# First hand-synchronised adaLN block: LayerNorm modulation, 16-head causal attention with split-bf16 scores, gated output projection and MoE feed-forward, looped over batches on five engines

A Trainium2 kernel in raw Bass, reviewed for correctness before it was run.

## The reference

~~~python
import numpy as np
import jax
import jax.numpy as jnp
def _softmax(x, axis=-1):
    return jax.nn.softmax(x, axis=axis)
def _gelu(x):
    return jax.nn.gelu(x, approximate=True)
def _silu(x):
    return jax.nn.silu(x)
def _sigmoid(x):
    return jax.nn.sigmoid(x)
def _layernorm(x, axis=-1, eps=1e-05):
    m = jnp.mean(x, axis=axis, keepdims=True)
    v = jnp.var(x, axis=axis, keepdims=True)
    return (x - m) / jnp.sqrt(v + eps)
def _scatter_add(tgt, idx, src, axis=0):
    return tgt.at[idx].add(src)
def _segment_sum(src, seg, n):
    return jax.ops.segment_sum(src, seg, n)
kernel_name = 'mk_adaln_d1_jaxref_r4_1bcd97'
def setup_inputs(seed: int=0):
    np.random.seed(seed)
    _w = jnp.asarray
    def _L0_attn_setup():
        import jax, jax.numpy as jnp
        import numpy as np
        B, T, K, H = (2, 512, 256, 16)
        key = jax.random.key(seed)
        ks = jax.random.split(key, 9)
        sc = 0.02
        return {'x': jax.random.normal(ks[0], (B, T, K), dtype=jnp.float32), 'Wq_w': jax.random.normal(ks[1], (K, K), dtype=jnp.float32) * sc, 'Wq_b': jax.random.normal(ks[2], (K,), dtype=jnp.float32) * sc, 'Wk_w': jax.random.normal(ks[3], (K, K), dtype=jnp.float32) * sc, 'Wk_b': jax.random.normal(ks[4], (K,), dtype=jnp.float32) * sc, 'Wv_w': jax.random.normal(ks[5], (K, K), dtype=jnp.float32) * sc, 'Wv_b': jax.random.normal(ks[6], (K,), dtype=jnp.float32) * sc, 'Wo_w': jax.random.normal(ks[7], (K, K), dtype=jnp.float32) * sc, 'Wo_b': jax.random.normal(ks[8], (K,), dtype=jnp.float32) * sc}
    _L0_attn_in = _L0_attn_setup()
    def _L0_ffn_setup():
        import jax, jax.numpy as jnp
        import numpy as np
        E = 8
        K = 2
        D = 256
        B, N = (4, 1024)
        DC = 128
        key = jax.random.key(seed)
        ks = jax.random.split(key, 6)
        x = jax.random.normal(ks[0], (B, N, D), jnp.float32)
        cond = jax.random.normal(ks[1], (B, N, DC), jnp.float32)
        mask = jnp.ones((B, N), jnp.float32)
        W_shared = jax.random.normal(ks[2], (D, D), jnp.float32) * 0.02
        W_expert = jax.random.normal(ks[3], (D, D), jnp.float32) * 0.02
        W_gate = jax.random.normal(ks[4], (D, E - 1), jnp.float32) * 0.02
        bias = jnp.zeros((D,), jnp.float32)
        return dict(x=x, cond=cond, mask=mask, W_shared=W_shared, W_expert=W_expert, W_gate=W_gate, bias=bias)
    _L0_ffn_in = _L0_ffn_setup()
    _L0_c = _w((lambda *s: np.random.randn(*s).astype(np.float32) * 0.05)(4, 256))
    _L0_wmod = _w((lambda *s: np.random.randn(*s).astype(np.float32) * 0.05)(256, 6 * 256) * 256 ** (-0.5))
    _d = {'L0_attn_x': _L0_attn_in['x'], 'L0_attn_Wq_w': _L0_attn_in['Wq_w'], 'L0_attn_Wq_b': _L0_attn_in['Wq_b'], 'L0_attn_Wk_w': _L0_attn_in['Wk_w'], 'L0_attn_Wk_b': _L0_attn_in['Wk_b'], 'L0_attn_Wv_w': _L0_attn_in['Wv_w'], 'L0_attn_Wv_b': _L0_attn_in['Wv_b'], 'L0_attn_Wo_w': _L0_attn_in['Wo_w'], 'L0_attn_Wo_b': _L0_attn_in['Wo_b'], 'L0_ffn_cond': _L0_ffn_in['cond'], 'L0_ffn_mask': _L0_ffn_in['mask'], 'L0_ffn_W_shared': _L0_ffn_in['W_shared'], 'L0_ffn_W_expert': _L0_ffn_in['W_expert'], 'L0_ffn_W_gate': _L0_ffn_in['W_gate'], 'L0_ffn_bias': _L0_ffn_in['bias'], 'L0_c': _L0_c, 'L0_wmod': _L0_wmod}
    _x0 = _d['L0_attn_x']
    _d['L0_attn_x'] = jax.random.normal(jax.random.fold_in(jax.random.key(seed), 1), (4, 1024, 256), dtype=_x0.dtype)
    del _x0
    return _d
def reference(L0_attn_x, L0_attn_Wq_w, L0_attn_Wq_b, L0_attn_Wk_w, L0_attn_Wk_b, L0_attn_Wv_w, L0_attn_Wv_b, L0_attn_Wo_w, L0_attn_Wo_b, L0_ffn_cond, L0_ffn_mask, L0_ffn_W_shared, L0_ffn_W_expert, L0_ffn_W_gate, L0_ffn_bias, L0_c, L0_wmod):
    def _L0_attn_ref(x, Wq_w, Wq_b, Wk_w, Wk_b, Wv_w, Wv_b, Wo_w, Wo_b):
        import jax, jax.numpy as jnp
        import numpy as np
        B, T, K, H = (2, 512, 256, 16)
        b, t, k = x.shape
        h = H
        s = k // h
        q = x @ Wq_w.T + Wq_b
        kk = x @ Wk_w.T + Wk_b
        v = x @ Wv_w.T + Wv_b
        q = q.reshape(b, t, h, s).transpose(0, 2, 1, 3)
        kk = kk.reshape(b, t, h, s).transpose(0, 2, 1, 3)
        v = v.reshape(b, t, h, s).transpose(0, 2, 1, 3)
        dot = jnp.einsum('bhqd,bhkd->bhqk', q, kk)
        causal = jnp.tril(jnp.ones((t, t), dtype=bool))
        dot = jnp.where(causal, dot, -jnp.inf)
        dot = dot / jnp.sqrt(jnp.asarray(k, dot.dtype))
        attn = jax.nn.softmax(dot, axis=-1)
        out = jnp.einsum('bhqk,bhkd->bhqd', attn, v)
        out = out.transpose(0, 2, 1, 3).reshape(b, t, k)
        return out @ Wo_w.T + Wo_b
    def _L0_ffn_ref(x, cond, mask, W_shared, W_expert, W_gate, bias):
        import jax, jax.numpy as jnp
        import numpy as np
        E = 8
        K = 2
        D = 256
        B, N = (4, 1024)
        DC = 128
        b, n, d = x.shape
        T = b * n
        xf = x.reshape(T, d)
        scores = jax.nn.softmax(xf @ W_gate, axis=-1)
        expert_weights, _ = jax.lax.top_k(scores, K)
        expert_weights = expert_weights / expert_weights.sum(-1, keepdims=True)
        expert_indices = (jnp.arange(T * K) % E).reshape(T, K)
        te = expert_indices.reshape(-1)
        w = expert_weights.reshape(-1)
        capacity = K * T // E
        order = jnp.argsort(te, stable=True)
        sorted_e = te[order]
        hist = jnp.bincount(te, length=E)
        starts = jnp.concatenate([jnp.zeros((1,), hist.dtype), jnp.cumsum(hist)[:-1]])
        pos = jnp.arange(T * K) - starts[sorted_e]
        valid = pos < capacity
        dest = jnp.where(valid, sorted_e * capacity + pos, E * capacity)
        tok = order // K
        gathered = jnp.zeros((E * capacity + 1, d), x.dtype).at[dest].set(xf[tok])
        gathered = gathered[:-1]
        y = gathered @ W_expert.T
        contrib = w[order][:, None] * y[jnp.minimum(dest, E * capacity - 1)]
        moe_out = jnp.zeros((T, d), x.dtype).at[tok].add(jnp.where(valid[:, None], contrib, 0.0))
        shared = xf @ W_shared.T
        out = (shared + moe_out + bias).reshape(b, n, d)
        return out
    x = L0_attn_x
    mod = (_silu(L0_c) @ L0_wmod).reshape(L0_c.shape[0], 6, 1, -1)
    sa, ca, ga, sb, cb, gb = (mod[:, 0], mod[:, 1], mod[:, 2], mod[:, 3], mod[:, 4], mod[:, 5])
    ga = (2 * (ga >= 0) - 1) * jnp.maximum(jnp.abs(ga), 0.25)
    gb = (2 * (gb >= 0) - 1) * jnp.maximum(jnp.abs(gb), 0.25)
    h = _layernorm(x, axis=-1) * (1 + ca) + sa
    x = x + ga * _L0_attn_ref(h, L0_attn_Wq_w, L0_attn_Wq_b, L0_attn_Wk_w, L0_attn_Wk_b, L0_attn_Wv_w, L0_attn_Wv_b, L0_attn_Wo_w, L0_attn_Wo_b)
    h = _layernorm(x, axis=-1) * (1 + cb) + sb
    x = x + gb * _L0_ffn_ref(h, L0_ffn_cond, L0_ffn_mask, L0_ffn_W_shared, L0_ffn_W_expert, L0_ffn_W_gate, L0_ffn_bias)
    return x
_drawn_inputs = setup_inputs
def setup_inputs(seed=0):
    import zlib
    import numpy as np
    out = dict(_drawn_inputs(seed))
    spreads = {'L0_ffn_bias': (0.0, 0.31)}
    factors = {'L0_attn_Wq_w': 8.0,
     'L0_attn_Wq_b': 8.0,
     'L0_attn_Wk_w': 8.0,
     'L0_attn_Wk_b': 8.0,
     'L0_attn_Wv_w': 8.0,
     'L0_attn_Wv_b': 8.0,
     'L0_attn_Wo_w': 8.0,
     'L0_attn_Wo_b': 8.0,
     'L0_ffn_W_gate': 8.0}
    for name, (base, spread) in spreads.items():
        noise = np.random.default_rng([zlib.crc32(name.encode()), seed]).standard_normal(out[name].shape)
        drawn = base * np.exp(spread * noise) if base else spread * noise
        out[name] = jnp.asarray(drawn.astype(out[name].dtype))
    for name, factor in factors.items():
        out[name] = (out[name] * factor).astype(out[name].dtype)
    return out
~~~

## The kernel

A first version; none has passed the check yet.

The kernel computes the whole adaLN block for four batches in raw Bass, with one instruction stream per engine and explicit semaphores. Queries and keys are split into three bf16 parts and stacked into 96 contraction rows, so bf16 matmuls keep near-fp32 scores. Three further rows carry the negated row maximum into the transposed score matmul. The gates are folded into the output weights and biases once per batch. The MoE collapses to one expert matmul scaled by the sum of the two normalised top weights.

~~~python
from contextlib import ExitStack
import concourse.bass as bass
from concourse import mybir
from concourse.alu_op_type import AluOpType as ALU
ACT = mybir.ActivationFunctionType
AX = mybir.AxisListType
F32 = mybir.dt.float32
BF16 = mybir.dt.bfloat16
P = 128
B, T, D = 4, 1024, 256
H, DH = 16, 16
NB = T // P
KT = D // P
CH = 512
NC = T // CH
HG = 4
NG = H // HG
E_GATE = 7
LN_EPS = 1e-5
GATE_FLOOR = 0.25
SCORE_SCALE = 1.0 / D ** 0.5
MASKED = -3.0e38
Q_PARTS = (0, 0, 1, 1, 0, 2)
K_PARTS = (0, 1, 0, 1, 2, 0)
ROWS = DH * len(Q_PARTS)
MROWS = 3
MOD_SA, MOD_CA, MOD_GA, MOD_SB, MOD_CB, MOD_GB = range(6)
def max_tiles():
    tiles = []
    for i in range(NB):
        for half in range(2):
            keys = min((i + 1) * P - half * CH, CH)
            if keys <= 0:
                continue
            heads = max(n for n in (1, 2, 4) if n * keys <= CH)
            for h in range(0, HG, heads):
                tiles.append((i, half, h, heads, half * CH, keys))
    return tiles
def units():
    out = []
    for c in range(NC):
        for j in range((c + 1) * CH // P):
            first = max(c * CH, j * P)
            out.append((c, j, first, (c + 1) * CH - first, j * P >= c * CH))
    return out
MAX_TILES = max_tiles()
UNITS = units()
NMT, NU = len(MAX_TILES), len(UNITS)
NEXP = 2 * NU
NDIAG = sum(u[4] for u in UNITS)
NP_BUF = 3
CHUNK_END = [sum(u[0] <= c for u in UNITS) for c in range(NC)]
def schedule():
    cost = [t[3] * t[5] for t in MAX_TILES]
    widths = [u[3] for u in UNITS]
    out, done, n = [], 0, 0
    for u in range(NU):
        share = sum(cost) * sum(widths[:u + 1]) / sum(widths[:NU - 2])
        while n < NMT and done < share:
            done += cost[n]
            n += 1
        out.append(n)
    return out
SCHEDULE = schedule()
def adaln_block(nc, x, wq_t, wk_t, wv_t, wo_t, ws_t, we_t, wgate, bq, bk, bv, bo, bf, c_t, wmod, out):
    with ExitStack() as ctx:
        def sb(name, shape, dt=F32):
            return ctx.enter_context(nc.sbuf_tensor(name, shape, dt))
        def pb(name, shape, dt=F32):
            return ctx.enter_context(nc.psum_tensor(name, shape, dt))
        def sem(name):
            return ctx.enter_context(nc.semaphore(name))
        wq = sb("wq", [P, KT, D])
        wk = sb("wk", [P, KT, D])
        wv = sb("wv", [P, KT, D])
        wo = sb("wo", [P, KT, D])
        wse = sb("wse", [P, KT, 2 * D])
        wg = sb("wg", [P, KT, E_GATE])
        wo_g = sb("wo_g", [P, KT, D])
        wse_g = sb("wse_g", [P, KT, 2 * D])
        bqk = sb("bqk", [P, 2, KT])
        bv_bc = sb("bv_bc", [P, D])
        bob_bc = sb("bob_bc", [P, 2, D])
        gate_bc = sb("gate_bc", [P, B, 2, D])
        gbias = sb("gbias", [P, 2, D])
        modc = sb("modc", [P, 6, KT, B])
        ct = sb("ct", [P, KT, B])
        ect = sb("ect", [P, KT, B])
        silu = sb("silu", [P, KT, B])
        grow = sb("grow", [B, 2 * D])
        sel = sb("sel", [B, B, P])
        ident = sb("ident", [P, P])
        ident_b = sb("ident_b", [P, P], BF16)
        mask_b = sb("mask_b", [P, P], BF16)
        nhalf = sb("nhalf", [P, NB])
        xs = sb("xs", [P, NB, D])
        xg = sb("xg", [P, NB, D])
        xn = sb("xn", [P, NB, D])
        ht = sb("ht", [P, KT, T])
        stats = sb("stats", [P, NB, 6])
        mv = sb("mv", [P, NB, 2])
        ve = sb("ve", [P, NB])
        rstd = sb("rstd", [P, NB])
        stage = sb("stage", [P, 2, CH])
        gsign, gabs = stage[0:B, 0, :], stage[0:B, 1, :]
        rest = sb("rest", [P, 2, CH])
        parts = sb("parts", [P, 2, 3, KT, T], BF16)
        wm = parts[:, 0, :, :, :].rearrange("p r k n -> p (r k n)").bitcast(F32).rearrange("p (k n) -> p k n", k=KT)
        v = sb("v", [P, NB, H, 2 * DH])
        qs = [sb(f"qs{i}", [P, HG, T], BF16) for i in range(2)]
        ks = [sb(f"ks{i}", [P, HG, T], BF16) for i in range(2)]
        mpart = sb("mpart", [P, HG, NB, 2])
        mx = sb("mx", [P, HG * NB])
        mrest = sb("mrest", [P, HG * NB])
        m3 = sb("m3", [P, MROWS, HG * NB], BF16)
        mrow = sb("mrow", [MROWS * HG * NB, P], BF16)
        probs = [sb(f"probs{i}", [P, HG, CH]) for i in range(NP_BUF)]
        ot = sb("ot", [P, NG, T])
        rec = sb("rec", [P, 2, H])
        on = sb("on", [P, 2, H, DH])
        ont = sb("ont", [P, 2, KT, P])
        x1 = sb("x1", [P, NB, D])
        logit = sb("logit", [P, NB, 8])
        lmax = sb("lmax", [P, NB])
        lexp = sb("lexp", [P, NB, 8])
        lsum = sb("lsum", [P, NB])
        score = sb("score", [P, NB, 8])
        top8 = sb("top8", [P, NB, 8])
        tsum = sb("tsum", [P, NB])
        wtop = sb("wtop", [P, NB, 2])
        wsum = sb("wsum", [P, NB])
        y = sb("y", [P, 2, D])
        ps_t = [pb(f"ps_t{i}", [P, 2, CH]) for i in range(2)]
        work = [ps_t[i // 2][:, i % 2, :] for i in range(4)]
        ps_m = [pb(f"ps_m{i}", [P, CH]) for i in range(2)]
        ps_o = pb("ps_o", [P, CH])
        ps_x = pb("ps_x", [P, CH])
        ps_mt = ps_x[:, 0:P // 2].bitcast(BF16)
        scratch = nc.dram_tensor("parts_scratch", [B, 2, 3, D, T], BF16, kind="Internal").ap()
        w_loaded = sem("w_loaded")
        x_loaded = sem("x_loaded")
        pool_const = sem("pool_const")
        dve_const = sem("dve_const")
        c_exp = sem("c_exp")
        silu_step = sem("silu_step")
        mod_mm = sem("mod_mm")
        mod_step = sem("mod_step")
        gate_ready = sem("gate_ready")
        bc_mm = sem("bc_mm")
        bc_evac = sem("bc_evac")
        gbias_ready = sem("gbias_ready")
        w_scaled = sem("w_scaled")
        ln_stats = sem("ln_stats")
        ln_mv = sem("ln_mv")
        ln_rstd = sem("ln_rstd")
        xn_ready = sem("xn_ready")
        h_tr = sem("h_tr")
        h_ready = sem("h_ready")
        xg_ready = sem("xg_ready")
        qk_mm = sem("qk_mm")
        qk_evac = sem("qk_evac")
        p1_ready = sem("p1_ready")
        r_ready = sem("r_ready")
        p2_ready = sem("p2_ready")
        p3_ready = sem("p3_ready")
        parts_stored = [sem(f"parts_stored{i}") for i in range(KT)]
        stack_loaded = [sem(f"stack_loaded{i}") for i in range(2)]
        v_mm = sem("v_mm")
        v_ready = sem("v_ready")
        s_mm = sem("s_mm")
        s_red = sem("s_red")
        m_step = sem("m_step")
        m3_ready = sem("m3_ready")
        m_tr = sem("m_tr")
        mrow_ready = sem("mrow_ready")
        mrow_loaded = [sem(f"mrow_loaded{i}") for i in range(2)]
        st_mm = sem("st_mm")
        exp_done = sem("exp_done")
        diag_done = sem("diag_done")
        pv_done = sem("pv_done")
        po_evac = sem("po_evac")
        o_tr = sem("o_tr")
        rec_ready = sem("rec_ready")
        on_ready = sem("on_ready")
        on_tr = sem("on_tr")
        ont_ready = sem("ont_ready")
        wo_mm = sem("wo_mm")
        x1_ready = sem("x1_ready")
        x1b_ready = sem("x1b_ready")
        gate_mm = sem("gate_mm")
        g_step = sem("g_step")
        g_exp = sem("g_exp")
        ffn_mm = sem("ffn_mm")
        y_ready = sem("y_ready")
        out_ready = sem("out_ready")
        out_stored = sem("out_stored")
        N_WLOADS = 14
        G_STEPS = 6 + NB + 4
        xv = x.rearrange("b (n p) d -> b p n d", p=P)
        ov = out.rearrange("b (n p) d -> b p n d", p=P)
        def apart(engine):
            engine.nop(nofuse=True)
        block = ctx.enter_context(nc.Block())
        @block.sync
        def _(sp):
            def load_x(b):
                sp.dma_start(xs[:, :, :], xv[bass.ds(b, 1)].rearrange("o p n d -> (o p) n d")).then_inc(x_loaded, 16)
            def store_parts(b, mt):
                for which in range(2):
                    sp.wait_ge(p3_ready, 8 * b + 4 * mt + 2 * which + 2)
                    for part in range(3):
                        sp.dma_start(scratch[bass.ds(b, 1), which, part, mt * P:(mt + 1) * P, :]
                                     .rearrange("o p n -> (o p) n"),
                                     parts[:, which, part, mt, :]).then_inc(parts_stored[mt], 16)
            def load_stacks(b, t):
                sp.wait_ge(parts_stored[t // 2], 96 * b + 96)
                apart(sp)
                sp.wait_ge(st_mm, NEXP * (NG * b + max(t - 1, 0)))
                f0 = t * HG * DH
                for which, dst, order in ((0, qs, Q_PARTS), (1, ks, K_PARTS)):
                    for r, part in enumerate(order):
                        src = scratch[bass.ds(b, 1), which, part, f0:f0 + HG * DH, :]
                        sp.dma_start(dst[t % 2][r * DH:(r + 1) * DH, :, :],
                                     src.rearrange("o (h d) n -> (o d) h n", d=DH)
                                     ).then_inc(stack_loaded[t % 2], 16)
            def load_mrows(b, t):
                sp.wait_ge(mrow_ready, 4 * b + t + 1)
                n = HG * NB
                for r in range(MROWS):
                    sp.dma_start(qs[t % 2][ROWS + r:ROWS + r + 1, :, :].rearrange("o h (i q) -> o (h i) q", q=P),
                                 mrow[r * n:(r + 1) * n, :]).then_inc(mrow_loaded[t % 2], 16)
            sp.dma_start(xs[:, :, :], xv[0]).then_inc(x_loaded, 16)
            for dst, src in ((wq, wq_t), (wk, wk_t), (wv, wv_t), (wo, wo_t)):
                sp.dma_start(dst[:, :, :], src.rearrange("(k p) n -> p k n", p=P)).then_inc(w_loaded, 16)
            sp.dma_start(wse[:, :, 0:D], ws_t.rearrange("(k p) n -> p k n", p=P)).then_inc(w_loaded, 16)
            sp.dma_start(wse[:, :, D:2 * D], we_t.rearrange("(k p) n -> p k n", p=P)).then_inc(w_loaded, 16)
            sp.dma_start(wg[:, :, :], wgate.rearrange("(k p) n -> p k n", p=P)).then_inc(w_loaded, 16)
            sp.dma_start(bqk[:, 0, :], bq).then_inc(w_loaded, 16)
            sp.dma_start(bqk[:, 1, :], bk).then_inc(w_loaded, 16)
            for dst, src in ((bv_bc[:, :], bv), (bob_bc[:, 0, :], bo), (bob_bc[:, 1, :], bf)):
                sp.dma_start(dst, src.to_broadcast([P, D])).then_inc(w_loaded, 16)
            sp.dma_start(ct[:, :, :], c_t.rearrange("(k p) n -> p k n", p=P)).then_inc(w_loaded, 16)
            sp.dma_start(wm[:, :, :], wmod.rearrange("(k p) n -> p k n", p=P)).then_inc(w_loaded, 16)
            def batch(b, more):
                store_parts(b, 0)
                load_stacks(b, 0)
                store_parts(b, 1)
                load_stacks(b, 1)
                load_mrows(b, 0)
                if more:
                    after = sp.snap(b + 1)
                    sp.wait_ge(xn_ready, 2 * NB * b + NB)
                    sp.wait_ge(xg_ready, NB * b + NB)
                    apart(sp)
                    load_x(after)
                load_mrows(b, 1)
                load_stacks(b, 2)
                load_mrows(b, 2)
                load_stacks(b, 3)
                load_mrows(b, 3)
                for half in range(2):
                    n0 = half * NB // 2
                    sp.wait_ge(out_ready, NB * b + n0 + NB // 2)
                    sp.dma_start(ov[bass.ds(b, 1), :, n0:n0 + NB // 2, :].rearrange("o p n d -> (o p) n d"),
                                 x1[:, n0:n0 + NB // 2, :]).then_inc(out_stored, 16)
            with sp.Fori(0, B - 1) as b:
                batch(b, True)
            batch(B - 1, False)
            sp.wait_ge(out_stored, 2 * 16 * B)
            for mt in range(KT):
                sp.wait_ge(parts_stored[mt], 96 * B)
        @block.gpsimd
        def _(pool):
            def consts():
                pool.memset(ident[:, :], 0.0).then_inc(pool_const, 1)
                pool.memset(ident_b[:, :], 0.0).then_inc(pool_const, 1)
                pool.memset(mask_b[:, :], 0.0).then_inc(pool_const, 1)
                pool.memset(sel[:, :, :], 0.0).then_inc(pool_const, 1)
                pool.memset(nhalf[:, :], -0.5).then_inc(pool_const, 1)
                pool.wait_ge(pool_const, 5)
                for m in (ident, ident_b):
                    pool.affine_select(out=m[:, :], in_=m[:, :], compare_op=ALU.not_equal, fill=1.0, base=0,
                                       pattern=[[-1, P]], channel_multiplier=1).then_inc(pool_const, 1)
                pool.affine_select(out=mask_b[:, :], in_=mask_b[:, :], compare_op=ALU.is_ge, fill=MASKED,
                                   base=0, pattern=[[-1, P]], channel_multiplier=1).then_inc(pool_const, 1)
                pool.affine_select(out=sel[:, :, :], in_=sel[:, :, :], compare_op=ALU.not_equal, fill=1.0,
                                   base=0, pattern=[[-1, B], [0, P]], channel_multiplier=1).then_inc(pool_const, 1)
            def scale_weights(b):
                pool.wait_ge(wo_mm, NB * b)
                pool.wait_ge(ffn_mm, NB * b)
                ga = gate_bc[:, bass.ds(b, 1), 0, :]
                gb = gate_bc[:, bass.ds(b, 1), 1, :]
                for e, g in enumerate((ga, gb)):
                    pool.tensor_tensor(gbias[:, e:e + 1, :], bob_bc[:, e:e + 1, :], g, ALU.mult).then_inc(gbias_ready, 1)
                for k in range(KT):
                    pool.tensor_tensor(wo_g[:, k:k + 1, :], wo[:, k:k + 1, :], ga, ALU.mult).then_inc(w_scaled, 1)
                    for e in range(2):
                        pool.tensor_tensor(wse_g[:, k:k + 1, e * D:(e + 1) * D], wse[:, k:k + 1, e * D:(e + 1) * D],
                                           gb, ALU.mult).then_inc(w_scaled, 1)
            def rstd_of(n):
                pool.wait_ge(ln_mv, NB * n + NB)
                pool.wait_ge(xn_ready, NB * n)
                apart(pool)
                pool.tensor_scalar(ve[:, :], mv[:, :, 1], LN_EPS, None, ALU.add).then_inc(ln_rstd, 1)
                pool.wait_ge(ln_rstd, 2 * n + 1)
                pool.tensor_tensor(rstd[:, :], ve[:, :], nhalf[:, :], ALU.pow).then_inc(ln_rstd, 1)
            def add_bias(b, dst, src, which, ready):
                pool.wait_ge(gbias_ready, 2 * b + 2)
                for i in range(NB):
                    pool.tensor_tensor(dst[:, i, :], src[:, i, :], gbias[:, which, :], ALU.add).then_inc(ready, 1)
            def rest_of(b, n):
                mt, which, c = n // 4, n // 2 % 2, n % 2
                pool.wait_ge(p1_ready, 8 * b + n + 1)
                pool.wait_ge(p3_ready, 8 * b + max(n - 1, 0))
                pool.tensor_tensor(rest[:, n % 2, :], stage[:, n % 2, :],
                                   parts[:, which, 0, mt, c * CH:(c + 1) * CH], ALU.subtract).then_inc(r_ready, 1)
            def third(b, n):
                mt, which, c = n // 4, n // 2 % 2, n % 2
                pool.wait_ge(p2_ready, 8 * b + n + 1)
                pool.tensor_tensor(parts[:, which, 2, mt, c * CH:(c + 1) * CH], rest[:, n % 2, :],
                                   parts[:, which, 1, mt, c * CH:(c + 1) * CH], ALU.subtract).then_inc(p3_ready, 1)
            def diagonals(b, t):
                d = 0
                for u, (c, j, first, width, diagonal) in enumerate(UNITS):
                    if not diagonal:
                        continue
                    pool.wait_ge(exp_done, NEXP * (4 * b + t) + 2 * u + 2)
                    pr = probs[u % NP_BUF][:, :, 0:P]
                    apart(pool)
                    pool.affine_select(out=pr, in_=pr, compare_op=ALU.is_ge, fill=0.0, base=0,
                                       pattern=[[0, HG], [1, P]], channel_multiplier=-1).then_inc(diag_done, 1)
                    d += 1
            consts()
            pool.wait_ge(bc_evac, B)
            pool.wait_ge(w_loaded, 16 * N_WLOADS)
            with pool.Fori(0, B) as b:
                rstd_of(2 * b)
                for n in range(9):
                    if n < 8:
                        rest_of(b, n)
                    if n >= 1:
                        third(b, n - 1)
                scale_weights(b)
                pool.wait_ge(x_loaded, 16 * b + 16)
                pool.wait_ge(x1_ready, NB * b)
                add_bias(b, xg, xs, 0, xg_ready)
                for t in range(NG):
                    diagonals(b, t)
                rstd_of(2 * b + 1)
                pool.wait_ge(xn_ready, NB * (2 * b + 1) + NB)
                add_bias(b, x1, x1, 1, x1b_ready)
        @block.scalar
        def _(act):
            def modulate(b, second):
                s, c = (MOD_SB, MOD_CB) if second else (MOD_SA, MOD_CA)
                for i in range(4):
                    k, ch = i // 2, i % 2
                    act.wait_ge(h_tr, 4 * (2 * b + second) + i + 1)
                    apart(act)
                    act.activation(ht[:, k, ch * CH:(ch + 1) * CH], work[i], ACT.Identity,
                                   bias=modc[:, s, k, bass.ds(b, 1)], scale=modc[:, c, k, bass.ds(b, 1)]
                                   ).then_inc(h_ready, 1)
            def qk_evacuate(b):
                for n in range(8):
                    mt, which = n // 4, n // 2 % 2
                    act.wait_ge(qk_mm, 8 * b + n + 1)
                    act.wait_ge(r_ready, 8 * b + max(n - 1, 0))
                    act.activation(stage[:, n % 2, :], work[n % 4], ACT.Identity,
                                   bias=bqk[:, which, mt:mt + 1]).then_inc(qk_evac, 1)
            def exps(b, t):
                for u, (c, j, first, width, diagonal) in enumerate(UNITS):
                    for pr in range(2):
                        act.wait_ge(st_mm, NEXP * (4 * b + t) + 2 * u + pr + 1)
                        if pr == 0:
                            if t == 0 and u < NP_BUF:
                                act.wait_ge(pv_done, NG * NU * b)
                            else:
                                act.wait_ge(pv_done, NG * NU * b + NU * t + u - NP_BUF + 1)
                        act.activation(probs[u % NP_BUF][:, 2 * pr:2 * pr + 2, 0:width], ps_t[pr][:, :, 0:width],
                                       ACT.Exp, scale=SCORE_SCALE).then_inc(exp_done, 1)
            def on_evacuate(b):
                for i in range(NB):
                    act.wait_ge(on_tr, NB * b + i + 1)
                    act.wait_ge(wo_mm, NB * b + max(i - 1, 0))
                    act.activation(ont[:, i % 2, :, :], ps_m[i % 2][:, 0:D].rearrange("p (k n) -> p k n", k=KT),
                                   ACT.Copy).then_inc(ont_ready, 1)
            act.wait_ge(w_loaded, 16 * N_WLOADS)
            act.activation(ect[:, :, :], ct[:, :, :], ACT.Exp, scale=-1.0).then_inc(c_exp, 1)
            act.wait_ge(mod_step, 3)
            with act.Fori(0, B) as b:
                modulate(b, 0)
                qk_evacuate(b)
                for t in range(NG):
                    exps(b, t)
                on_evacuate(b)
                modulate(b, 1)
                act.wait_ge(g_step, G_STEPS * b + 3)
                act.activation(lexp[:, :, :], lexp[:, :, :], ACT.Exp).then_inc(g_exp, 1)
        @block.vector
        def _(dve):
            def spread(a, n):
                return a[:, :].rearrange("p (i o) -> p i o", o=1).to_broadcast([P, NB, n])
            def statistics(n, src, i):
                dve.bn_stats(stats[:, i, :], src[:, i, :]).then_inc(ln_stats, 1)
            def aggregate(n):
                for i in range(NB):
                    dve.wait_ge(ln_stats, NB * n + i + 1)
                    apart(dve)
                    dve.bn_aggr(mv[:, i, :], stats[:, i, :]).then_inc(ln_mv, 1)
            def normalise(n, src):
                dve.wait_ge(ln_rstd, 2 * n + 2)
                dve.wait_ge(h_tr, 4 * n)
                for i in range(NB):
                    dve.tensor_scalar(xn[:, i, :], src[:, i, :], mv[:, i, 0:1], rstd[:, i:i + 1],
                                      ALU.subtract, ALU.mult).then_inc(xn_ready, 1)
            def split(b):
                for n in range(9):
                    if n < 8:
                        mt, which, c = n // 4, n // 2 % 2, n % 2
                        if n % 4 == 0:
                            dve.wait_ge(parts_stored[mt], 96 * b)
                        dve.wait_ge(qk_evac, 8 * b + n + 1)
                        dve.tensor_copy(parts[:, which, 0, mt, c * CH:(c + 1) * CH],
                                        stage[:, n % 2, :]).then_inc(p1_ready, 1)
                    if n >= 1:
                        m = n - 1
                        mt, which, c = m // 4, m // 2 % 2, m % 2
                        dve.wait_ge(r_ready, 8 * b + m + 1)
                        dve.tensor_copy(parts[:, which, 1, mt, c * CH:(c + 1) * CH],
                                        rest[:, m % 2, :]).then_inc(p2_ready, 1)
            def values(b):
                dve.wait_ge(pv_done, NG * NU * b)
                for n in range(NB // 2):
                    dve.wait_ge(v_mm, NB // 2 * b + n + 1)
                    for i in range(2):
                        ins = dve.tensor_tensor(v[:, 2 * n + i, :, 0:DH],
                                                work[n][:, i * D:(i + 1) * D].rearrange("p (h d) -> p h d", d=DH),
                                                bv_bc[:, :].rearrange("p (h d) -> p h d", d=DH), ALU.add)
                        ins.then_inc(v_ready, 1)
            def maxima(b, t, k):
                i, half, h0, heads, key0, keys = MAX_TILES[k]
                dve.wait_ge(s_mm, NMT * (4 * b + t) + k + 1)
                dve.tensor_reduce(mpart[:, h0:h0 + heads, i, half],
                                  ps_m[k % 2][:, 0:heads * keys].rearrange("p (h n) -> p h n", h=heads),
                                  AX.X, ALU.max).then_inc(s_red, 1)
            def split_maxima(b, t):
                base = 4 * (4 * b + t)
                dve.wait_ge(s_red, NMT * (4 * b + t) + NMT)
                dve.tensor_reduce(mx[:, :], mpart[:, :, :, :].rearrange("p h i a -> p (h i) a"),
                                  AX.X, ALU.max).then_inc(m_step, 1)
                dve.wait_ge(m_step, base + 1)
                dve.wait_ge(m_tr, 4 * b + t)
                dve.tensor_scalar(m3[:, 0, :], mx[:, :], -1.0, None, ALU.mult).then_inc(m_step, 1)
                dve.wait_ge(m_step, base + 2)
                dve.scalar_tensor_tensor(out=mrest[:, :], in0=mx[:, :], scalar=-1.0, in1=m3[:, 0, :],
                                         op0=ALU.mult, op1=ALU.subtract).then_inc(m_step, 1)
                dve.wait_ge(m_step, base + 3)
                dve.tensor_copy(m3[:, 1, :], mrest[:, :]).then_inc(m_step, 1)
                dve.wait_ge(m_step, base + 4)
                dve.tensor_tensor(m3[:, 2, :], mrest[:, :], m3[:, 1, :], ALU.subtract).then_inc(m3_ready, 1)
            def maxima_rows(b, t):
                dve.wait_ge(m_tr, 4 * b + t + 1)
                if t == 0:
                    dve.wait_ge(mrow_loaded[1], 96 * b)
                else:
                    dve.wait_ge(mrow_loaded[(t - 1) % 2], 96 * b + 48 * ((t - 1) // 2 + 1))
                dve.tensor_copy(mrow[:, :], ps_mt[0:MROWS * HG * NB, :]).then_inc(mrow_ready, 1)
            def out_evacuate(b, t, c):
                dve.wait_ge(pv_done, NU * (4 * b + t) + CHUNK_END[c])
                if t == 0:
                    dve.wait_ge(o_tr, NB * b)
                dve.tensor_copy(ot[:, t, c * CH:(c + 1) * CH], ps_o[:, :]).then_inc(po_evac, 1)
            def attention(b, t):
                k = 0
                for u in range(NU):
                    while t + 1 < NG and k < NMT and k < SCHEDULE[u]:
                        maxima(b, t + 1, k)
                        k += 1
                    if u == CHUNK_END[0]:
                        out_evacuate(b, t, 0)
                if t + 1 < NG:
                    split_maxima(b, t + 1)
                    maxima_rows(b, t + 1)
                out_evacuate(b, t, 1)
            def project_out(b):
                for i in range(NB + 2):
                    if i < NB:
                        dve.wait_ge(o_tr, NB * b + i + 1)
                        o3 = work[i % 4].rearrange("p (h r) -> p h r", r=2 * DH)
                        dve.reciprocal(rec[:, i % 2, :], o3[:, :, DH]).then_inc(rec_ready, 1)
                        dve.wait_ge(rec_ready, NB * b + i + 1)
                        dve.wait_ge(on_tr, NB * b + max(i - 1, 0))
                        dve.tensor_tensor(on[:, i % 2, :, :], o3[:, :, 0:DH],
                                          rec[:, i % 2, :].rearrange("p (h o) -> p h o", o=1).to_broadcast([P, H, DH]),
                                          ALU.mult).then_inc(on_ready, 1)
                    if i >= 2:
                        m = i - 2
                        dve.wait_ge(wo_mm, NB * b + m + 1)
                        if m == 0:
                            dve.wait_ge(xg_ready, NB * b + NB)
                            dve.wait_ge(out_stored, 32 * b)
                        dve.tensor_tensor(x1[:, m, :], [ps_x, ps_o][m % 2][:, 0:D], xg[:, m, :],
                                          ALU.add).then_inc(x1_ready, 1)
                        dve.wait_ge(x1_ready, NB * b + m + 1)
                        statistics(2 * b + 1, x1, m)
            def gate(b):
                step = [0]
                def link(ins):
                    step[0] += 1
                    ins.then_inc(g_step, 1)
                    dve.wait_ge(g_step, G_STEPS * b + step[0])
                dve.wait_ge(gate_mm, b + 1)
                link(dve.tensor_copy(logit[:, :, 0:E_GATE],
                                     ps_x[:, 0:8 * NB].rearrange("p (i e) -> p i e", e=8)[:, :, 0:E_GATE]))
                link(dve.tensor_reduce(lmax[:, :], logit[:, :, :], AX.X, ALU.max))
                link(dve.tensor_tensor(lexp[:, :, :], logit[:, :, :], spread(lmax, 8), ALU.subtract))
                dve.wait_ge(g_exp, b + 1)
                link(dve.tensor_reduce(lsum[:, :], lexp[:, :, :], AX.X, ALU.add))
                link(dve.reciprocal(lsum[:, :], lsum[:, :]))
                link(dve.tensor_tensor(score[:, :, :], lexp[:, :, :], spread(lsum, 8), ALU.mult))
                for i in range(NB):
                    apart(dve)
                    link(dve.max(top8[:, i, :], score[:, i, :]))
                link(dve.tensor_reduce(tsum[:, :], top8[:, :, 0:2], AX.X, ALU.add))
                link(dve.reciprocal(tsum[:, :], tsum[:, :]))
                link(dve.tensor_tensor(wtop[:, :, :], top8[:, :, 0:2], spread(tsum, 2), ALU.mult))
                link(dve.tensor_reduce(wsum[:, :], wtop[:, :, :], AX.X, ALU.add))
            def finish(b):
                dve.wait_ge(x1b_ready, NB * b + NB)
                for i in range(NB):
                    dve.wait_ge(ffn_mm, NB * b + i + 1)
                    dve.scalar_tensor_tensor(out=y[:, i % 2, :], in0=work[i % 4][:, D:2 * D],
                                             scalar=wsum[:, i:i + 1], in1=x1[:, i, :],
                                             op0=ALU.mult, op1=ALU.add).then_inc(y_ready, 1)
                    dve.wait_ge(y_ready, NB * b + i + 1)
                    dve.tensor_tensor(x1[:, i, :], work[i % 4][:, 0:D], y[:, i % 2, :], ALU.add).then_inc(out_ready, 1)
            def modulation():
                dve.wait_ge(c_exp, 1)
                dve.tensor_scalar(ect[:, :, :], ect[:, :, :], 1.0, None, ALU.add).then_inc(silu_step, 1)
                dve.wait_ge(silu_step, 1)
                dve.reciprocal(ect[:, :, :], ect[:, :, :]).then_inc(silu_step, 1)
                dve.wait_ge(silu_step, 2)
                dve.tensor_tensor(silu[:, :, :], ct[:, :, :], ect[:, :, :], ALU.mult).then_inc(silu_step, 1)
                dve.wait_ge(mod_mm, 2)
                dve.tensor_copy(modc[:, :, :, :].rearrange("p m k b -> p (m k b)"),
                                ps_x[:, 0:6 * KT * B]).then_inc(mod_step, 1)
                dve.wait_ge(mod_step, 1)
                for m in (MOD_CA, MOD_CB):
                    dve.tensor_scalar(modc[:, m, :, :], modc[:, m, :, :], 1.0, None, ALU.add).then_inc(mod_step, 1)
                dve.tensor_copy(grow[:, :], ps_o[0:B, :]).then_inc(mod_step, 1)
                dve.wait_ge(mod_step, 4)
                dve.tensor_scalar(gsign, grow[:, :], 0.0, 2.0, ALU.is_ge, ALU.mult).then_inc(mod_step, 1)
                dve.scalar_tensor_tensor(out=gabs, in0=grow[:, :], scalar=-1.0, in1=grow[:, :],
                                         op0=ALU.mult, op1=ALU.max).then_inc(mod_step, 1)
                dve.wait_ge(mod_step, 6)
                dve.tensor_scalar(gabs, gabs, GATE_FLOOR, None, ALU.max).then_inc(mod_step, 1)
                dve.wait_ge(mod_step, 7)
                dve.scalar_tensor_tensor(out=grow[:, :], in0=gsign, scalar=-1.0, in1=gabs,
                                         op0=ALU.add, op1=ALU.mult).then_inc(gate_ready, 1)
                for b in range(B):
                    dve.wait_ge(bc_mm, b + 1)
                    dve.tensor_copy(gate_bc[:, b, :, :].rearrange("p a d -> p (a d)"), work[b]).then_inc(bc_evac, 1)
            dve.memset(v[:, :, :, DH:2 * DH], 1.0).then_inc(dve_const, 1)
            dve.memset(mpart[:, :, :, :], MASKED).then_inc(dve_const, 1)
            dve.memset(logit[:, :, :], MASKED).then_inc(dve_const, 1)
            for i in range(2):
                dve.memset(ks[i][ROWS:ROWS + MROWS, :, :], 1.0).then_inc(dve_const, 1)
            dve.wait_ge(dve_const, 5)
            modulation()
            with dve.Fori(0, B) as b:
                dve.wait_ge(x_loaded, 16 * b + 16)
                for i in range(NB):
                    statistics(2 * b, xs, i)
                aggregate(2 * b)
                normalise(2 * b, xs)
                split(b)
                values(b)
                for k in range(NMT):
                    maxima(b, 0, k)
                split_maxima(b, 0)
                maxima_rows(b, 0)
                for t in range(NG):
                    attention(b, t)
                project_out(b)
                aggregate(2 * b + 1)
                normalise(2 * b + 1, x1)
                gate(b)
                finish(b)
        @block.tensor
        def _(pe):
            def transpose_h(n):
                for i in range(4):
                    k, ch = i // 2, i % 2
                    if k == 0:
                        pe.wait_ge(xn_ready, NB * n + 4 * ch + 4)
                    for q in range(4):
                        blk = 4 * ch + q
                        mm = pe.transpose(work[i][:, q * P:(q + 1) * P], xn[:, blk, k * P:(k + 1) * P], ident[:, :])
                    mm.then_inc(h_tr, 1)
            def project_qk(b):
                pe.wait_ge(h_ready, 4 * (2 * b) + 4)
                for n in range(8):
                    mt, which, c = n // 4, n // 2 % 2, n % 2
                    if n >= 4:
                        pe.wait_ge(qk_evac, 8 * b + n - 3)
                    for k in range(KT):
                        mm = pe.matmul(work[n % 4], (wq, wk)[which][:, k, mt * P:(mt + 1) * P],
                                       ht[:, k, c * CH:(c + 1) * CH], start=(k == 0), stop=(k == KT - 1))
                    mm.then_inc(qk_mm, 1)
            def project_v(b):
                for n in range(NB // 2):
                    pe.wait_ge(qk_evac, 8 * b + 5 + n)
                    for i in range(2):
                        blk = 2 * n + i
                        for k in range(KT):
                            mm = pe.matmul(work[n][:, i * D:(i + 1) * D], ht[:, k, blk * P:(blk + 1) * P],
                                           wv[:, k, :], start=(k == 0), stop=(k == KT - 1))
                    mm.then_inc(v_mm, 1)
            def scores(b, t, k):
                i, half, h0, heads, key0, keys = MAX_TILES[k]
                if k == 0:
                    pe.wait_ge(stack_loaded[t % 2], 192 * (2 * b + t // 2) + 192)
                pe.wait_ge(s_red, NMT * (4 * b + t) + max(k - 1, 0))
                for h in range(heads):
                    hh = h0 + h
                    o = ps_m[k % 2][:, h * keys:(h + 1) * keys]
                    diagonal = key0 + keys == (i + 1) * P
                    mm = pe.matmul(o, qs[t % 2][0:ROWS, hh, i * P:(i + 1) * P], ks[t % 2][0:ROWS, hh, key0:key0 + keys],
                                   start=True, stop=not diagonal)
                    if diagonal:
                        mm = pe.matmul(o[:, keys - P:keys], ident_b[:, :], mask_b[:, :], start=False, stop=True)
                mm.then_inc(s_mm, 1)
            def transpose_maxima(b, t):
                pe.wait_ge(m3_ready, 4 * b + t + 1)
                pe.transpose(ps_mt[0:MROWS * HG * NB, :], m3[:, :, :].rearrange("p r n -> p (r n)"),
                             ident_b[:, :]).then_inc(m_tr, 1)
            def scores_t(b, t, u):
                c, j, first, width, diagonal = UNITS[u]
                if u == 0:
                    pe.wait_ge(mrow_loaded[t % 2], 48 * (2 * b + t // 2) + 48)
                for pr in range(2):
                    e = NEXP * t + 2 * u + pr
                    pe.wait_ge(exp_done, NEXP * NG * b + max(e - 1, 0))
                    for h in range(2):
                        hh = 2 * pr + h
                        mm = pe.matmul(ps_t[pr][:, h, 0:width], ks[t % 2][0:ROWS + MROWS, hh, j * P:(j + 1) * P],
                                       qs[t % 2][0:ROWS + MROWS, hh, first:first + width], start=True, stop=True)
                    mm.then_inc(st_mm, 1)
            def weigh_values(b, t, u):
                c, j, first, width, diagonal = UNITS[u]
                last = u + 1 == NU or UNITS[u + 1][0] != c
                pe.wait_ge(exp_done, NEXP * (4 * b + t) + 2 * u + 2)
                if diagonal:
                    pe.wait_ge(diag_done, NDIAG * (4 * b + t) + sum(x[4] for x in UNITS[:u + 1]))
                if j == 0:
                    pe.wait_ge(po_evac, NC * (4 * b + t) + c)
                for hh in range(HG):
                    mm = pe.matmul(ps_o[32 * hh:32 * hh + 32, CH - width:CH], v[:, j, HG * t + hh, :],
                                   probs[u % NP_BUF][:, hh, 0:width], start=(j == 0), stop=last)
                mm.then_inc(pv_done, 1)
            def attention(b, t):
                k = 0
                for u in range(NU):
                    scores_t(b, t, u)
                    while t + 1 < NG and k < SCHEDULE[u]:
                        scores(b, t + 1, k)
                        k += 1
                    if u >= 1:
                        weigh_values(b, t, u - 1)
                if t + 1 < NG:
                    transpose_maxima(b, t + 1)
                weigh_values(b, t, NU - 1)
            def project_out(b):
                pe.wait_ge(po_evac, NC * NG * b + NC * NG)
                pe.wait_ge(w_scaled, 6 * b + 6)
                for i in range(NB + 2):
                    if i < NB:
                        if i >= 4:
                            pe.wait_ge(on_ready, NB * b + i - 3)
                        for t in range(NG):
                            mm = pe.transpose(work[i % 4][:, t * P:(t + 1) * P], ot[:, t, i * P:(i + 1) * P], ident[:, :])
                        mm.then_inc(o_tr, 1)
                    if 1 <= i <= NB:
                        m = i - 1
                        pe.wait_ge(on_ready, NB * b + m + 1)
                        pe.wait_ge(ont_ready, NB * b + max(m - 1, 0))
                        for k in range(KT):
                            mm = pe.transpose(ps_m[m % 2][:, k * P:(k + 1) * P],
                                              on[:, m % 2, 8 * k:8 * k + 8, :].rearrange("p h d -> p (h d)"), ident[:, :])
                        mm.then_inc(on_tr, 1)
                    if i >= 2:
                        m = i - 2
                        pe.wait_ge(ont_ready, NB * b + m + 1)
                        pe.wait_ge(x1_ready, NB * b + max(m - 1, 0))
                        for k in range(KT):
                            mm = pe.matmul([ps_x, ps_o][m % 2][:, 0:D], ont[:, m % 2, k, :], wo_g[:, k, :],
                                           start=(k == 0), stop=(k == KT - 1))
                        mm.then_inc(wo_mm, 1)
            def gate_logits(b):
                pe.wait_ge(h_ready, 4 * (2 * b + 1) + 4)
                pe.wait_ge(x1_ready, NB * b + NB)
                for i in range(NB):
                    for k in range(KT):
                        mm = pe.matmul(ps_x[:, 8 * i:8 * i + E_GATE], ht[:, k, i * P:(i + 1) * P], wg[:, k, :],
                                       start=(k == 0), stop=(k == KT - 1))
                mm.then_inc(gate_mm, 1)
            def ffn(b):
                for i in range(NB):
                    if i >= 4:
                        pe.wait_ge(out_ready, NB * b + i - 3)
                    for k in range(KT):
                        mm = pe.matmul(work[i % 4], ht[:, k, i * P:(i + 1) * P], wse_g[:, k, :],
                                       start=(k == 0), stop=(k == KT - 1))
                    mm.then_inc(ffn_mm, 1)
            pe.wait_ge(w_loaded, 16 * N_WLOADS)
            pe.wait_ge(silu_step, 3)
            for m in range(6 * KT):
                for k in range(KT):
                    mm = pe.matmul(ps_x[:, m * B:(m + 1) * B], wm[:, k, m * P:(m + 1) * P], silu[:, k, :],
                                   start=(k == 0), stop=(k == KT - 1))
            mm.then_inc(mod_mm, 1)
            for e, m in enumerate((MOD_GA, MOD_GB)):
                for k in range(KT):
                    mm = pe.matmul(ps_o[0:B, e * D:(e + 1) * D], silu[:, k, :], wm[:, k, m * D:(m + 1) * D],
                                   start=(k == 0), stop=(k == KT - 1))
            mm.then_inc(mod_mm, 1)
            pe.wait_ge(gate_ready, 1)
            pe.wait_ge(pool_const, 9)
            for b in range(B):
                pe.matmul(work[b], sel[:, b, :], grow[:, :], start=True, stop=True).then_inc(bc_mm, 1)
            pe.wait_ge(bc_evac, B)
            with pe.Fori(0, B) as b:
                pe.wait_ge(out_ready, NB * b)
                transpose_h(2 * b)
                project_qk(b)
                project_v(b)
                for k in range(NMT):
                    scores(b, 0, k)
                transpose_maxima(b, 0)
                pe.wait_ge(v_ready, NB * b + NB)
                for t in range(NG):
                    attention(b, t)
                project_out(b)
                transpose_h(2 * b + 1)
                gate_logits(b)
                ffn(b)
def kernel(L0_attn_x, L0_attn_Wq_w, L0_attn_Wq_b, L0_attn_Wk_w, L0_attn_Wk_b, L0_attn_Wv_w, L0_attn_Wv_b,
           L0_attn_Wo_w, L0_attn_Wo_b, L0_ffn_cond, L0_ffn_mask, L0_ffn_W_shared, L0_ffn_W_expert,
           L0_ffn_W_gate, L0_ffn_bias, L0_c, L0_wmod):
    import numpy as np
    import concourse.bacc as bacc
    from concourse.bass_utils import run_bass_kernel_spmd
    def rows(a):
        return np.ascontiguousarray(a)
    def turned(a):
        return np.ascontiguousarray(np.asarray(a).T)
    def line(a):
        return rows(a).reshape(1, -1)
    arrays = {
        "x": rows(L0_attn_x), "wq_t": turned(L0_attn_Wq_w), "wk_t": turned(L0_attn_Wk_w),
        "wv_t": turned(L0_attn_Wv_w), "wo_t": turned(L0_attn_Wo_w), "ws_t": turned(L0_ffn_W_shared),
        "we_t": turned(L0_ffn_W_expert), "wgate": rows(L0_ffn_W_gate),
        "bq": turned(rows(L0_attn_Wq_b).reshape(KT, P)), "bk": turned(rows(L0_attn_Wk_b).reshape(KT, P)),
        "bv": line(L0_attn_Wv_b), "bo": line(L0_attn_Wo_b), "bf": line(L0_ffn_bias),
        "c_t": turned(L0_c), "wmod": rows(L0_wmod),
    }
    nc = bacc.Bacc("TRN2", target_bir_lowering=False, num_devices=1)
    args = {n: nc.dram_tensor(n, a.shape, mybir.dt.from_np(a.dtype), kind="ExternalInput").ap()
            for n, a in arrays.items()}
    args["out"] = nc.dram_tensor("out", (B, T, D), F32, kind="ExternalOutput").ap()
    adaln_block(nc, **args)
    r = run_bass_kernel_spmd(nc, [arrays], core_ids=[0])
    return r.results[0]["out"]
~~~

## The check

The check is the build for the chip, then a run in the instruction-level simulator with its race detector on. The run must end, and the outputs must be finite and agree with the reference within bounds. The ways it can end:

A. it passes
B. a data race: two accesses to the same memory (SBUF, PSUM or DRAM) that nothing orders, a PSUM bank conflict among them
C. a semaphore race: a wait that different increments can meet, or an increment or clear that is not ordered with a wait and can change what the wait sees
D. deadlock or hang: instructions wait on each other for ever, whether the build finds the cycle, the simulator stops, or the run times out
E. NaN or inf turns up in an output or on the way
F. wrong values: finite, but they differ from the reference by more than the check allows
G. a read of memory that was never written or still holds another tile's data, or an access out of bounds
H. the build refuses the kernel: no space, an operand or instruction that the hardware rules do not allow, or a check of the builder such as low-precision accumulation
I. the chip stops the program with an error

## The review, before the run

**Space.** The SBUF tensors add up to about 209.9 KB per partition. The Trainium skill's SBUF page gives 224 KiB less a 16 KiB scratch, or about 208 KiB, so about 3 KB is left. PSUM is `ps_t` 4 banks, `ps_m` 2, `ps_o` 1 and `ps_x` 1, exactly 8.

**Counts.** NMT is 38, NU is 12, NEXP is 24 and NDIAG is 8.
- `w_loaded` receives 14 DMAs, matching `N_WLOADS`.
- `stack_loaded` gains 192 per t and is awaited at `192 * (2 * b + t // 2) + 192`.
- `mrow_loaded` gains 48 per t, `parts_stored` 96 per batch and half, and `out_stored` 32 per batch.
- `G_STEPS` is 18, and `gate` has 18 links.
- Every DMA semaphore is awaited only at a full total. Its next increments follow that wait, so no partial count can satisfy it.

**Score stacks.** `load_stacks` waits for `st_mm` to reach `NEXP * (NG * b + max(t - 1, 0))`, so the transposed scores of t-2 have finished with `qs[t % 2]`. `load_mrows` follows in SP order and inherits that wait. `mrow` is rewritten only after the previous `mrow_loaded` total.

**PSUM reuse.**
- `scores` waits for `s_red` k-1 and `scores_t` for `exp_done` e-1; both protect the bank used two steps earlier.
- `ps_o` restarts at j == 0 only after `po_evac`. Its first matmul is 512 wide and later ones use `CH-width:CH`. The four heads sit in separate quadrants, so their open groups do not clear each other, by the Trainium skill's PSUM page.
- `ps_x` passes from modulation to maxima, projection and gate through `gate_ready`, `m3_ready`, `po_evac` and `x1_ready`.

**probs.** The exponential waits for `pv_done` of u-3. NU is divisible by 3, so the rotation holds across t. Pool masks after both halves of `exp_done`, and PE waits for `diag_done`.

**Aliases.** `wm` lies over `parts`; DVE waits for `mod_mm` 2 before it can write there. `gsign` and `gabs` lie over `stage`; ACT's first write follows `gate_ready` through PE.

**Same-engine reads.** The reductions, the `m_step` chain, `rec`, `x1` into `bn_stats`, and `y` each have a wait on their own semaphore. `rest` is protected through `r_ready` and `p2_ready`.

**Deadlock.** SP, PE and DVE visit t in compatible order. The waits put before `load_x` are only `xn_ready`, which DVE raises in `normalise`, and `xg_ready`, which Pool raises before `diagonals`. `SCHEDULE` reaches 38 at u = 9, before `transpose_maxima`. DVE evacuates chunk 0 at u == 4, after PE has issued unit 3. In `project_out`, on_tr, ont_ready, wo_mm and x1_ready step consistently for i = 0 to 9.

**Unwritten data.** `mpart` half 1 for early blocks, logit column 7, the ones in `v` and rows 96 to 98 of `ks` are all set by memsets. `qs` rows 96 to 98 are read only after `mrow_loaded`.

**Numerics.** The six part products cover all terms above roughly 2^-24. MASKED is finite in bf16, and adding a score leaves it finite. Unmasked exponentials above the diagonal stay moderate at scale 1/16 before they are zeroed. Each expert receives exactly its capacity of 1024, so `wsum` times the expert output is the MoE result. The gate sign, floor and mod order match the reference.

**Least trusted.** The builder's acceptance of unusual operands:
- `load_mrows` copies 32 partitions into one row, `[32, 128]` into `[1, 32, 128]`, equal only up to a unit dimension.
- `modulate` gives ACT register-held bias and scale pointers.
- `weigh_values` writes an fp32 result at PSUM partition 96. The Trainium skill's TensorE page lists that column tile as legal.
- `rstd_of` uses `ALU.pow` on Pool.

The `apart` nops suggest that wait-fusion limits were considered. `scale_weights` has a register wait and a register operand without one. No line shown closes these points, but none contradicts a stated rule.

Chances: A 55%, B 8%, C 3%, D 5%, E 2%, F 6%, G 4%, H 15%, I 2%.

Forecast: A

## The result

The version passed the check.

## Why

The run shows that the version builds, ends without a reported race and agrees with the reference. No earlier try and no run with a part left out is shown. The reasons below are read from the code, and every slip named is not run.

**Transposed scores.** In attention `ps_t[pr]` is written by PE and read by ACT. Pair `e` reuses the banks of pair e-2, and `pe.wait_ge(exp_done, NEXP * NG * b + max(e - 1, 0))` counts through e-2. With `e - 2` in place of `e - 1`, PE could overwrite a bank that ACT is still reading.

**Probabilities.** Unit u reuses the buffer of unit u-3. The count `u - NP_BUF + 1` is u-2, so units 0 to u-3 are finished. Across t the rotation holds because NU is 12, a multiple of 3. Without the `+ 1` the count would no longer name unit u-3, and the reuse would rest on PE's program order: `weigh_values` of u-3 stands before the scores of unit u, whose `st_mm` ACT awaits.

**Open groups in `ps_o`.** Four heads accumulate in one bank over the units of a chunk, each with `start=(j == 0)`. They do not clear each other because `ps_o[32 * hh:32 * hh + 32, ...]` gives each head a whole quadrant, and `v` is padded to 2 * DH = 32 columns. Two heads of 16 rows in one quadrant would have shared its written bits and would not have been independent.

**Stage and rest.** ACT's `r_ready` wait covers both readers of `stage`, since `rest_of` first waits for `p1_ready`. Pool's `p3_ready` wait covers DVE's read of `rest`, since `third` waits for `p2_ready`.

**The single `xs` buffer.** It has two readers, DVE and Pool. `load_x` waits for both `xn_ready` and `xg_ready`. Without the second, the next batch could land under Pool's `add_bias`.

**DVE and PE in attention.** PE weighs unit 3 in its trip u = 4, before its unit-4 values need `po_evac`. DVE runs `out_evacuate(b, t, 0)` in its own trip u = 4, after only the maxima whose scores PE has issued by then. `SCHEDULE` reaches 38 at u = 9, so `transpose_maxima` finds every tile issued.

**Space.** The SBUF tensors come to 209,864 bytes per partition, against the limit of about 208 KiB counted in the review. The overlay of `wm` on `parts` saves 12,288, more than the remaining 3 KB or so.

**Operand forms.** The `mrow` copy into one row, register-held bias and scale, fp32 output at partition 96 and `ALU.pow` on Pool were settled by the build and run, not by reading.

**What the pass does not settle.**
- `wsum` adds two weights just divided by their own sum, so it is 1 to rounding in kernel and reference alike. Wrong but finite gate scores would hardly show.
- The row maximum shifts all of a query's scores equally and cancels in the softmax. An inexact maximum would hardly show unless an exponential overflowed or all underflowed.
- With these inputs the modulation values are near 0.001, so the gates sit at the floor of 0.25 and mainly their signs are tested. The shift and the scale are tested weakly.
- The bounds and the margin by which they were met are not shown.

## On a chip

No chip run is shown, so speed and whether ScalarE's `Exp`, Pool's `ALU.pow` and the fp32 matmuls stay within the same bounds on silicon remain open. The code gives every cross-engine hand-over that was traced a semaphore, but only the simulator and its race detector have tested them.

## The review in hindsight

The forecast was right. Two steps decided it. The totals 38, 12, 24 and 8 were worked out from the code, and the reuse waits were checked for `ps_t`, `ps_m`, `probs`, `qs` and `mrow`. The unfamiliar operand forms were then not read as refusals: "No line shown closes these points, but none contradicts a stated rule." The run accepted all four.

One real gap lies in the numerics. The review says that "`wsum` times the expert output is the MoE result", which is true, but does not add that `wsum` is 1 by construction. `wtop` is `top8[:, :, 0:2]` times the reciprocal of its own sum. Likewise its numerics paragraph looks at the masked scores for finiteness but does not say that the row maximum cancels in the softmax. Seeing this would have shown that much of the gate and maximum code could hardly produce a wrong-value failure, and also that a pass is weak evidence for it.

The claim that every DMA semaphore is awaited at a full total was stated without tracing each one. It does hold.

## What to carry to other kernels

For each buffer that rotates, turn the wait into "units 0 to n are finished" and compare n with the unit that last used the slot, also where the outer loop wraps round. When a buffer has two readers, look for a wait that covers both, directly or through a chain. Accumulation groups open at the same time in one PSUM bank need separate quadrants if each begins with its own start. Before taking a pass as proof of a formula, ask whether its result cancels or is constant in the reference too.
